# A change to a kernel

A Trainium2 kernel in raw Bass. Each change is traced through the code before it is run; then its result is given, and at the end why.

## The inputs

From the reference program:

~~~python
kernel_name = 'mk_gnn_ffn_d1_gnn_r32_0107b0'
~~~

The reference program's inputs, by name, type and shape:

~~~text
x: float32 [625, 256]
src: int32 [20000]
dst: int32 [20000]
L0_gnn_W0: float32 [512, 256]
L0_gnn_b0: float32 [256]
L0_gnn_W1: float32 [512, 256]
L0_gnn_b1: float32 [256]
L0_gnn_W2: float32 [512, 256]
L0_gnn_b2: float32 [256]
L0_gnn_Wf: float32 [1024, 256]
L0_gnn_bf: float32 [256]
L0_ffn_Wg: float32 [256, 8]
L0_ffn_bg: float32 [8]
L0_ffn_W1: float32 [8, 256, 512]
L0_ffn_b1: float32 [8, 512]
L0_ffn_W2: float32 [8, 512, 256]
L0_ffn_b2: float32 [8, 256]
~~~

## The kernel

This version passes the check below. Parts that the changes do not touch are left out, as marked.

~~~python
import concourse.bass as bass
from concourse import mybir
from contextlib import ExitStack
import numpy as np
NODES = 625
EDGES = 20000
D = 256
LEVELS = 3
EXPERTS = 8
HID = 512
EPS = 1e-5
P = 128
NT = -(-NODES // P)
NPAD = NT * P
LAST = NODES - (NT - 1) * P
KC = D // P
HC = HID // P
EP = 125
ET = EDGES // EP
# ... lines 20 to 31 stand in the diff
SLOT_TILES = MAX_TILES + AHEAD
def build(nc, x, src, dst, W, B, Wf, bf, Wg, bg, W1, b1, W2, b2, out):
    f32, f32r = mybir.dt.float32, mybir.dt.float32r
    bf16, i32, i16, u32 = mybir.dt.bfloat16, mybir.dt.int32, mybir.dt.int16, mybir.dt.uint32
    ALU = mybir.AluOpType
    ACT = mybir.ActivationFunctionType
    AX = mybir.AxisListType
    ds = bass.ds
    ys_dram = nc.dram_tensor("ys_rows", [MAX_TILES * P, D], f32, kind="Internal").ap()
    ctx = ExitStack()
    with ctx:
        def sb(name, shape, dt, scope=ctx):
            return scope.enter_context(nc.sbuf_tensor(name, shape, dt))
        def sem(name):
            return ctx.enter_context(nc.semaphore(name))
# ... lines 47 to 52 left out
        ident = sb("ident", [P, P], f32)
        ones_rowf = sb("ones_rowf", [1, P], f32)
        ones_sq = sb("ones_sq", [P, P], f32r)
# ... lines 56 to 62 left out
        newton = sb("newton", [P, NT], f32)
        iota_lo = sb("iota_lo", [P, P], i16)
        gnn = ExitStack()
# ... lines 66 to 84 stand in the diff
        ys_hi = sb("ys_hi", [P, NT, 2 * D], f32r, gnn)
        ys_lo = sb("ys_lo", [P, NT, 2 * D], f32r, gnn)
# ... lines 87 to 111 stand in the diff
        b2_bc = sb("b2_bc", [P, EXPERTS, D], f32, ffn)
        x2 = sb("x2", [P, NT, D], f32, ffn)
        x2_hi = sb("x2_hi", [P, NT, D], f32r, ffn)
        x2_lo = sb("x2_lo", [P, NT, D], f32r, ffn)
        x2_t = sb("x2_t", [P, KC, NPAD], f32, ffn)
# ... lines 117 to 148 left out
        y_back = sb("y_back", [P, NT, 2, D], f32, ffn)
        ffn.close()
        bank = [ctx.enter_context(nc.psum_tensor(f"bank{i}", [P, 512], f32)) for i in range(2)]
        cnt_ps = ctx.enter_context(nc.psum_tensor("cnt_ps", [P, 1024], f32))
        bank += [cnt_ps[:, 0:512], cnt_ps[:, 512:1024]]
        bank += [ctx.enter_context(nc.psum_tensor("bank4", [P, 512], f32))]
        g_ps = [ctx.enter_context(nc.psum_tensor(f"g_ps{i}", [P, 512], f32)) for i in range(3)]
# ... lines 156 to 161 stand in the diff
        ffn_w_in = sem("ffn_w_in")
        ffn_b_in = sem("ffn_b_in")
        consts = sem("consts")
        x_zeroed = sem("x_zeroed")
        pool_chain = sem("pool_chain")
        w_split = sem("w_split")
        b_split = sem("b_split")
# ... lines 169 to 181 stand in the diff
        xn_t_done = sem("xn_t_done")
# ... lines 183 to 194 stand in the diff
        ys_hi_done = sem("ys_hi_done")
        ys_ready = sem("ys_ready")
        z_done = sem("z_done")
# ... lines 198 to 221 left out
        out_stored = sem("out_stored")
        block = ctx.enter_context(nc.Block())
        x_rows = x[0:(NT - 1) * P, :].rearrange("(t p) d -> p t d", p=P)
# ... lines 225 to 242 stand in the diff
            for i, b in enumerate(B + [bf]):
                sp.dma_start(b_rows[i:i + 1, :], b.unsqueeze(0)).then_inc(small_in, 16)
            for l in range(LEVELS + 1):
                if l:
                    sp.wait_ge(w_split, l)
                if l < LEVELS:
                    sp.dma_start(w_stage[:, 0:2, :, :],
                                 W[l].rearrange("(h k p) d -> p h k d", h=2, k=KC)).then_inc(w_in[l], 16)
                sp.dma_start(w_stage[:, 2, :, :],
                             Wf[l * D:(l + 1) * D, :].rearrange("(k p) d -> p k d", k=KC)).then_inc(w_in[l], 16)
            sp.dma_start(wg_sb[:], Wg.rearrange("(k p) e -> p k e", k=KC)).then_inc(ffn_w_in, 16)
            sp.dma_start(bg_row[:], bg.unsqueeze(0)).then_inc(ffn_w_in, 16)
            for e in range(EXPERTS):
                sp.dma_start(w1_sb[:, e, :, :], W1[e].rearrange("(k p) h -> p k h", k=KC)).then_inc(ffn_w_in, 16)
                sp.dma_start(w2_sb[:, e, :, :], W2[e].rearrange("(k p) d -> p k d", k=HC)).then_inc(ffn_w_in, 16)
# ... lines 258 to 260 left out
            sp.wait_ge(x1_ready, NT)
            for e in range(EXPERTS):
                sp.dma_start(b1_bc[:, e, :], b1[e].partition_broadcast(P)).then_inc(ffn_b_in, 16)
            sp.dma_start(b2_bc[:], b2.rearrange("e d -> (e d)").partition_broadcast(P)
                         .rearrange("p (e d) -> p e d", e=EXPERTS)).then_inc(ffn_b_in, 16)
            sp.wait_ge(route_ready, 1)
            tiles = sp.value_load(owner_i[0:1, SLOT_TILES:SLOT_TILES + 1], min_val=MIN_TILES, max_val=MAX_TILES)
            sp.wait_ge(rows_filled, 16)
            with sp.Fori(0, tiles) as s:
                sp.wait_ge(y_ready, s + 1)
                sp.dma_start(ys_dram[ds(s * P, P), :], y_sb[:, ds(s, 1), :]).then_inc(y_stored, 16)
            for t in range(NT):
                rows = P if t < NT - 1 else LAST
                sp.wait_ge(out_ready, t + 1)
                sp.dma_start(out[t * P:t * P + rows, :], x1_sb[0:rows, t, :]).then_inc(out_stored, 16)
            sp.wait_ge(out_stored, 16 * NT)
        @block.gpsimd
        def _(pool):
            n = [0]
            def chain(ins):
                n[0] += 1
                ins.then_inc(pool_chain, 1)
                pool.wait_ge(pool_chain, n[0])
            pool.memset(x_sb[:, NT - 1, :], 0.0).then_inc(x_zeroed, 1)
            chain(pool.memset(ident[:], 0.0))
            pool.affine_select(out=ident[:], in_=ident[:], compare_op=ALU.not_equal, fill=1.0, base=0,
# ... lines 287 to 308 stand in the diff
            pool.wait_ge(small_in, 16 * (LEVELS + 1))
            chain(pool.tensor_copy(b_hi[:], b_rows[:]))
            pool.tensor_tensor(b_lo[:], b_rows[:], b_hi[:].bitcast(f32), ALU.subtract).then_inc(b_split, 1)
            def split_weights(l):
                r = l % 2
                pool.wait_ge(w_in[l], 32 if l < LEVELS else 16)
                if l >= 2:
# ... lines 316 to 323 stand in the diff
                pool.wait_ge(pool_chain, n[0])
                for i, part in parts:
                    pool.tensor_tensor(w_lo[:, r, :, i * D:(i + 1) * D], part,
                                       w_hi[:, r, :, i * D:(i + 1) * D].bitcast(f32), ALU.subtract)\
                        .then_inc(pool_chain, 1)
# ... lines 329 to 344 stand in the diff
                      allow_small_or_imprecise_dtypes=True).then_inc(ffn_consts, 1)
            pool.iota(node_id[:], pattern=[[P, NT]], base=0, channel_multiplier=1,
                      allow_small_or_imprecise_dtypes=True).then_inc(ffn_consts, 1)
            pool.iota(iota_s[:], pattern=[[1, SLOT_TILES], [0, EXPERTS]], base=0, channel_multiplier=0,
                      allow_small_or_imprecise_dtypes=True).then_inc(ffn_consts, 1)
            pool.memset(zeros_e[:], 0.0).then_inc(ffn_consts, 1)
            pool.iota(iota_slot[:], pattern=[[P, SLOT_TILES], [1, P]], base=0, channel_multiplier=0,
                      allow_small_or_imprecise_dtypes=True).then_inc(ffn_consts, 1)
# ... lines 353 to 355 left out
            pool.sem_inc(rows_stored, 1)
# ... lines 357 to 365 left out
        def _(act):
            act.wait_ge(var_ready, 1)
            act.activation(std[:], var_eps[:], ACT.Sqrt).then_inc(std_ready, 1)
            for i, (h, c) in enumerate(Z_OUT):
                act.wait_ge(ht_f_done, i + 1)
                a, b = HALVES[h]
                act.copy(ht_hi[:, c, a:b], ht_f[:, c, a:b]).then_inc(ht_hi_done, 1)
            def ys_upper(l, t):
# ... lines 374 to 392 stand in the diff
                        ys_upper(l, t)
                for i, (h, c) in enumerate(Z_OUT):
                    act.wait_ge(ht_f_done, 4 * (l + 1) + i + 1)
                    a, b = HALVES[h]
# ... lines 397 to 404 stand in the diff
                    act.wait_ge(up_done, s)
                act.copy(xt[:], gather_ps()).then_inc(xt_ready, 1)
                if s == 0:
# ... lines 408 to 410 left out
            tiles = act.value_load(owner_i[0:1, SLOT_TILES:SLOT_TILES + 1], min_val=MIN_TILES, max_val=MAX_TILES)
            with act.Fori(0, tiles) as s:
# ... lines 413 to 416 left out
                act.copy(xt[:], gather_ps()).then_inc(xt_ready, 1)
        @block.vector
        def _(dve):
            n = [0]
            def chain(ins):
                n[0] += 1
                ins.then_inc(vec, 1)
                dve.wait_ge(vec, n[0])
            def layer_norm_stats(tile_of, round_):
# ... lines 426 to 431 left out
                dve.tensor_scalar(var_eps[:], mv[:, :, 1], EPS, None, ALU.add).then_inc(var_ready, 1)
# ... lines 433 to 435 left out
                chain(dve.tensor_tensor(newton[:], newton[:], var_eps[:], ALU.mult))
                chain(dve.tensor_scalar(newton[:], newton[:], -0.5, 1.5, ALU.mult, ALU.add))
                chain(dve.tensor_tensor(rstd[:], rstd[:], newton[:], ALU.mult))
            dve.wait_ge(edges_in, 32)
            dve.tensor_single_scalar(hi_nat[:], src_nat[:], 7, ALU.arith_shift_right).then_inc(vec, 1)
            chain_after = dve.tensor_single_scalar(lo_nat[:], src_nat[:], P - 1, ALU.bitwise_and)
# ... lines 442 to 486 stand in the diff
                dve.tensor_scalar(xn[:, t, :], x_sb[:, t, :], mv[:, t, 0:1], rstd[:, t:t + 1],
                                  ALU.subtract, ALU.mult).then_inc(xn_ready, 1)
            def ht_lower(i):
                h, c = Z_OUT[i % 4]
                a, b = HALVES[h]
                dve.wait_ge(ht_hi_done, i + 1)
                dve.tensor_tensor(ht_lo[:, c, a:b], ht_f[:, c, a:b], ht_hi[:, c, a:b].bitcast(f32),
                                  ALU.subtract).then_inc(ht_ready, 1)
            def ys_lower(l, t):
                k = l * NT + t
                dve.wait_ge(ys_hi_done, k + 1)
                dve.tensor_tensor(ys_lo[:, t, :], bank[ys_bank(l, t)][:, :], ys_hi[:, t, :].bitcast(f32),
                                  ALU.subtract).then_inc(ys_ready, 1)
            for i, (h, c) in enumerate(Z_OUT):
                dve.wait_ge(xn_t_done, i + 1)
                a, b = HALVES[h]
# ... lines 503 to 537 stand in the diff
                        ys_lower(l, t)
                for i, (h, c) in enumerate(Z_OUT):
                    a, b = HALVES[h]
                    dve.wait_ge(z_done, 4 * l + i + 1)
                    dve.scalar_tensor_tensor(ht_f[:, c, a:b], bank[i][:, 0:b - a], 0.0, rdeg[:, a:b],
                                             ALU.max, ALU.mult).then_inc(ht_f_done, 1)
                    ht_lower(4 * (l + 1) + i)
            dve.wait_ge(g_done, 1)
            for t in range(NT):
                dve.tensor_tensor(x1_sb[:, t, :], g_tile(t), x_sb[:, t, :], ALU.add).then_inc(x1_ready, 1)
            dve.wait_ge(x1_ready, NT)
            layer_norm_stats(lambda t: x1_sb[:, t, :], 2)
            for t in range(NT):
                dve.tensor_scalar(x2[:, t, :], x1_sb[:, t, :], mv[:, t, 0:1], rstd[:, t:t + 1],
                                  ALU.subtract, ALU.mult).then_inc(x2_ready, 1)
# ... lines 553 to 555 left out
            for i in range(NT):
                dve.wait_ge(x2_t_ps, i + 1)
                dve.tensor_copy(x2_t[:, :, i * P:(i + 1) * P],
                                bank[i % 2][:, 0:D].rearrange("p (k s) -> p k s", k=KC)).then_inc(x2_t_ready, 1)
# ... lines 560 to 570 left out
            for k in range(2):
                last = dve.tensor_tensor(pick[:, k, :, :], iota_e[:], best_f[:, :, k:k + 1].broadcast_to((P, NT, EXPERTS)),
# ... lines 573 to 608 left out
            def add_b1(s):
                e = expert_of(s)
                dve.tensor_tensor(h_pre[:], bank[1][:, :], b1_bc[:, ds(e, 1), :], ALU.add).then_inc(pre_ready, 1)
# ... lines 612 to 615 left out
            for k in range(2):
                last = dve.tensor_tensor(slot_pick[:, k, :, :], pick[:, k, :, :], slot[:], ALU.mult)
# ... lines 618 to 620 left out
            dve.sem_inc(route_ready, 1)
# ... lines 622 to 627 left out
            with dve.Fori(0, tiles) as s:
                dve.wait_ge(t_done, s + 1)
                dve.tensor_copy(h_t[:], bank[2].rearrange("p (k s) -> p k s", k=HC)).then_inc(h_t_ready, 1)
# ... lines 631 to 646 left out
        def _(pe):
            def exact3(out_, lhs, rhs, first, last):
                (lh, ll), (rh, rl) = lhs, rhs
                pe.matmul(out_, lh, rh, start=first, stop=False, skip_group_check=True)
                pe.matmul(out_, lh, rl, start=False, stop=False, skip_group_check=True)
                return pe.matmul(out_, ll, rh, start=False, stop=last, skip_group_check=True)
            pe.wait_ge(consts, 1)
            pe.wait_ge(edge_nat_done, 2)
            for a in range(2):
                for j in range(EH):
# ... lines 657 to 673 stand in the diff
                last.then_inc(xn_t_done, 1)
            def ys_product(l, t):
                r, cols, o = l % 2, slice(t * P, (t + 1) * P), bank[ys_bank(l, t)]
                for k in range(KC):
                    exact3(o[:, :], (ht_hi[:, k, cols], ht_lo[:, k, cols]),
                           (w_hi[:, r, k, 0:2 * D], w_lo[:, r, k, 0:2 * D]), k == 0, False)
                pe.matmul(o[:, D:2 * D], row_pick[:, l, :], b_hi[:], start=False, stop=False,
                          skip_group_check=True)
                pe.matmul(o[:, D:2 * D], row_pick[:, l, :], b_lo[:], start=False, stop=True,
                          skip_group_check=True).then_inc(ys_done, 1)
            def g_product(l, t):
                r, cols = l % 2, slice(t * P, (t + 1) * P)
                for k in range(KC):
                    last = exact3(g_tile(t), (ht_hi[:, k, cols], ht_lo[:, k, cols]),
                                  (w_hi[:, r, k, 2 * D:], w_lo[:, r, k, 2 * D:]), False,
                                  l == LEVELS and k == KC - 1)
                return last
            pe.wait_ge(b_split, 2)
            for t in range(NT):
                pe.matmul(g_tile(t), row_pick[:, LEVELS, :], b_hi[:], start=t % 2 == 0, stop=False,
# ... lines 694 to 738 stand in the diff
                    for t in range(NT):
                        pe.wait_ge(ht_ready, 4 * l + (2 if t < 3 else 4))
# ... lines 741 to 764 stand in the diff
                last = g_product(LEVELS, t)
            last.then_inc(g_done, 1)
# ... lines 767 to 774 left out
            for t in range(NT):
                pe.wait_ge(x2_t_ready, t + 1)
                o = bank[4][:, t * EXPERTS:(t + 1) * EXPERTS]
                for k in range(KC):
                    pe.matmul(o, x2_t[:, k, t * P:(t + 1) * P], wg_sb[:, k, :], start=k == 0, stop=False,
                              skip_group_check=True)
# ... lines 781 to 787 left out
            def gather(s):
                pe.wait_ge(hot_ready, s + 1)
                for k in range(KC):
                    o = bank[0][:, k * P:(k + 1) * P]
                    for t in range(NT):
                        pe.matmul(o, x2_hi[:, t, k * P:(k + 1) * P], hot_slot[:, t, :], start=t == 0, stop=False,
                                  skip_group_check=True)
# ... lines 795 to 841 left out
~~~

## The check

Each version is built for the chip and then run in the instruction-level simulator with its race detector on. The run must end, and the outputs must be finite and agree with the reference within bounds. A version can fail by a data race, a semaphore race, a deadlock, NaN or inf, wrong values, a read of memory that it has not written, or a refusal by the build. The simulator fills memory that was never written with NaN and refuses most reads of bytes that still belong to an earlier tile. The race detector takes semaphore waits and drains, with what follows from them, as order. Queue order serves between TensorE's matmuls and transposes, except in the row-tile case below; on another engine it does not order a compute instruction's write after an earlier compute instruction's read, whatever the distance. It also counts as data races, when nothing orders them, two engines on one PSUM bank and 32-partition quadrant, reads included; two matmuls from different row tiles of one tiling mode into one bank and quadrant; and two Pool instructions in which different Q7 cores both read or both write the same 16 partitions, the cores being counted from each operand's start partition. A wait on an engine's compute instruction covers its earlier compute instructions. Most reads of SBUF or PSUM bytes last written under another tensor's name are refused, padding included.

## Change 1, to the kernel above

~~~diff
--- before.py
+++ after.py
@@ -20,12 +20,17 @@
 EH = 2
 EQ = ET // EH
 assert EP * ET == EDGES and EQ * EH == ET and EQ <= P
-WD = 32
-NW = NPAD // WD
-GROUPS = NT
-WPG = NW // GROUPS
-SHIFT = ET
-RING = 8
+CT = 5
+CHUNKS = ET // CT
+UNROLL = 4
+TURNS = CHUNKS // UNROLL
+WD = 48
+AW = NPAD + WD
+MAX_PASSES = -(-NODES // WD)
+KEY = 1024
+EXACT = 4096
+COVER = EXACT // (CT * EP)
+SEGMENTS = 4
 MAX_TILES = (2 * NODES + EXPERTS * (P - 1)) // P
 MIN_TILES = -(-2 * NODES // P)
 AHEAD = 3
@@ -66,19 +71,15 @@
         w_stage = sb("w_stage", [P, 3, KC, D], f32, gnn)
         w_hi = sb("w_hi", [P, 2, KC, 3 * D], f32r, gnn)
         w_lo = sb("w_lo", [P, 2, KC, 3 * D], f32r, gnn)
-        w_diff = sb("w_diff", [P, KC, D], f32, gnn)
         b_rows = sb("b_rows", [LEVELS + 1, D], f32, gnn)
         b_hi = sb("b_hi", [LEVELS + 1, D], f32r, gnn)
         b_lo = sb("b_lo", [LEVELS + 1, D], f32r, gnn)
         row_pick = sb("row_pick", [LEVELS + 1, LEVELS + 1, P], f32r, gnn)
-        a_f = sb("a_f", [P, NT, P], f32, gnn)
-        a_hi = sb("a_hi", [P, NT, NPAD], f32r, gnn)
-        a_lo = sb("a_lo", [P, NT, NPAD], f32r, gnn)
-        deg = sb("deg", [P, P], f32, gnn)
+        a_f = sb("a_f", [P, NT, AW], f32, gnn)
+        a_hi = sb("a_hi", [P, NT, AW], f32r, gnn)
         rdeg = sb("rdeg", [P, NPAD], f32, gnn)
-        dg_f = sb("dg_f", [P, P], f32, gnn)
+        dg_f = sb("dg_f", [P, NT, P], f32, gnn)
         dg_hi = sb("dg_hi", [P, NT, P], f32r, gnn)
-        dg_lo = sb("dg_lo", [P, NT, P], f32r, gnn)
         ht_f = sb("ht_f", [P, KC, NPAD], f32, gnn)
         ht_hi = sb("ht_hi", [P, KC, NPAD], f32r, gnn)
         ht_lo = sb("ht_lo", [P, KC, NPAD], f32r, gnn)
@@ -87,25 +88,28 @@
         xn = x1_sb
         src_nat = sb("src_nat", [EQ, EH, EP], i32, gnn)
         dst_nat = sb("dst_nat", [EQ, EH, EP], i32, gnn)
+        dst_chunk = sb("dst_chunk", [CHUNKS, CT * EP], i32, gnn)
         hi_nat = sb("hi_nat", [EQ, EH, EP], i32, gnn)
         lo_nat = sb("lo_nat", [EQ, EH, EP], i32, gnn)
         edge_nat = sb("edge_nat", [EQ, 2, EH, EP], f32, gnn)
-        edge_col = sb("edge_col", [EP, 2, ET], f32, gnn)
-        span = sb("span", [EQ, 2, EH], f32, gnn)
-        tile_id = sb("tile_id", [EQ, 2, EH], f32, gnn)
-        win_lo = sb("win_lo", [EQ, EH, NW], f32, gnn)
-        touch_a = sb("touch_a", [EQ, EH, NW], f32, gnn)
-        touch = sb("touch", [EQ, EH, NW], f32, gnn)
-        reach = sb("reach", [EQ, 2, EH, NW], f32, gnn)
-        reach_col = sb("reach_col", [2 * EH * NW, 1], f32, gnn)
-        reach_row = sb("reach_row", [1, 2, EH, NW], f32, gnn)
-        range_row = sb("range_row", [1, 4, NW], f32, gnn)
-        zero_row = sb("zero_row", [1, NW], f32, gnn)
-        range_i = sb("range_i", [1, 3, NW], i32, gnn)
-        iota_key = sb("iota_key", [P, NT, NPAD], i16, gnn)
-        hot_lo = sb("hot_lo", [EP, RING, P], bf16, gnn)
-        hot_key = sb("hot_key", [EP, RING, NT, WD], bf16, gnn)
-        zeros_bf = sb("zeros_bf", [1, NT * WD], bf16, gnn)
+        edge_key = sb("edge_key", [EP, ET], f32, gnn)
+        edge_rel = sb("edge_rel", [EP, 2, ET], f32, gnn)
+        edge_turn = sb("edge_turn", [EP, 2, UNROLL * CT], f32, gnn)
+        span = sb("span", [CHUNKS, 2], f32, gnn)
+        span_diag = sb("span_diag", [CHUNKS, 2, CHUNKS], f32, gnn)
+        span_bc = sb("span_bc", [P, 2, CHUNKS], f32, gnn)
+        width = sb("width", [1, CHUNKS], f32, gnn)
+        widest = sb("widest", [1, 1], f32, gnn)
+        steps = sb("steps", [1, MAX_PASSES], f32, gnn)
+        needed = sb("needed", [1, MAX_PASSES], f32, gnn)
+        covers = sb("covers", [CHUNKS, CHUNKS], f32, gnn)
+        cover_row = sb("cover_row", [1, 2], f32, gnn)
+        meta = sb("meta", [1, 2], f32, gnn)
+        meta_i = sb("meta_i", [1, 2], i32, gnn)
+        base_i = sb("base_i", [1, CHUNKS], i32, gnn)
+        iota_key = sb("iota_key", [P, NT, WD], i16, gnn)
+        hot_lo = sb("hot_lo", [EP, UNROLL * CT, P], bf16, gnn)
+        hot_key = sb("hot_key", [EP, UNROLL * CT, NT, WD], bf16, gnn)
         gnn.close()
         ffn = ExitStack()
         b1_bc = sb("b1_bc", [P, EXPERTS, HID], f32, ffn)
@@ -156,6 +160,7 @@
         def g_tile(t):
             return g_ps[t // 2][:, (t % 2) * D:(t % 2) * D + D]
         edges_in = sem("edges_in")
+        chunks_in = sem("chunks_in")
         x_in = sem("x_in")
         small_in = sem("small_in")
         w_in = [sem(f"w_in{l}") for l in range(LEVELS + 1)]
@@ -169,13 +174,16 @@
         ffn_consts = sem("ffn_consts")
         vec = sem("vec")
         edge_nat_done = sem("edge_nat_done")
-        reach_done = sem("reach_done")
+        span_ready = sem("span_ready")
+        span_ps = sem("span_ps")
+        covers_ready = sem("covers_ready")
+        covers_ps = sem("covers_ps")
         edge_t_done = sem("edge_t_done")
         edge_col_done = sem("edge_col_done")
-        reach_t_done = sem("reach_t_done")
-        reach_col_done = sem("reach_col_done")
-        reach_row_ps = sem("reach_row_ps")
-        ranges_ready = sem("ranges_ready")
+        base_ready = sem("base_ready")
+        a_zeroed = sem("a_zeroed")
+        window_moved = sem("window_moved")
+        pass_begun = sem("pass_begun")
         var_ready = sem("var_ready")
         std_ready = sem("std_ready")
         xn_ready = sem("xn_ready")
@@ -183,12 +191,13 @@
         ht_hi_done = sem("ht_hi_done")
         ht_f_done = sem("ht_f_done")
         ht_ready = sem("ht_ready")
-        pair_ready = sem("pair_ready")
-        pair_free = sem("pair_free")
-        window_done = sem("window_done")
-        window_free = sem("window_free")
-        a_hi_done = sem("a_hi_done")
-        a_lo_done = sem("a_lo_done")
+        turn_ready = sem("turn_ready")
+        hot_chunk = sem("hot_chunk")
+        chunk_free = sem("chunk_free")
+        chunk_done = sem("chunk_done")
+        a_written = sem("a_written")
+        pane_free = sem("pane_free")
+        a_complete = sem("a_complete")
         cnt_done = sem("cnt_done")
         dg_done = sem("dg_done")
         ys_done = sem("ys_done")
@@ -225,18 +234,19 @@
         HALVES = [(0, 3 * P), (3 * P, NPAD)]
         Z_OUT = [(h, c) for h in range(2) for c in range(KC)]
         def ys_bank(l, t):
-            return 4 if l == 0 or t % 2 == 0 else 0
+            return (4, 2, 3)[t % 3] if l == 0 else (4, 0)[t % 2]
+        SEG_TILES = [[0, 1], [2, 3], [4], []]
         def gather_ps():
             return bank[0][:, 0:D].rearrange("p (k s) -> p k s", k=KC)
-        def load_range(eng, w):
-            first = eng.value_load(range_i[0:1, 0, ds(w, 1)], min_val=0, max_val=ET - 1)
-            end = eng.value_load(range_i[0:1, 1, ds(w, 1)], min_val=1, max_val=ET)
-            shift = eng.value_load(range_i[0:1, 2, ds(w, 1)], min_val=1, max_val=SHIFT + NW * ET)
-            return first, end, shift
+        def passes(eng):
+            return eng.value_load(meta_i[0:1, 0:1], min_val=1, max_val=MAX_PASSES)
+        def window_start(eng, c):
+            return eng.value_load(base_i[0:1, ds(c, 1)], min_val=0, max_val=NPAD)
         @block.sync
         def _(sp):
             sp.dma_start(dst_nat[:], dst.rearrange("(j q e) -> q j e", j=EH, e=EP)).then_inc(edges_in, 16)
             sp.dma_start(src_nat[:], src.rearrange("(j q e) -> q j e", j=EH, e=EP)).then_inc(edges_in, 16)
+            sp.dma_start(dst_chunk[:], dst.rearrange("(c e) -> c e", c=CHUNKS)).then_inc(chunks_in, 16)
             sp.wait_ge(x_zeroed, 1)
             sp.dma_start(x_sb[:, 0:NT - 1, :], x_rows).then_inc(x_in, 16)
             sp.dma_start(x_sb[0:LAST, NT - 1, :], x[(NT - 1) * P:NODES, :]).then_inc(x_in, 16)
@@ -287,22 +297,18 @@
                                pattern=[[-1, P]], channel_multiplier=1).then_inc(consts, 1)
             pool.iota(iota_lo[:], pattern=[[1, P]], base=0, channel_multiplier=0,
                       allow_small_or_imprecise_dtypes=True).then_inc(consts, 1)
-            pool.iota(win_lo[:], pattern=[[0, EH], [WD, NW]], base=0, channel_multiplier=0,
+            pool.iota(iota_key[:], pattern=[[KEY, NT], [1, WD]], base=0, channel_multiplier=0,
                       allow_small_or_imprecise_dtypes=True).then_inc(consts, 1)
-            pool.iota(tile_id[:, 0, :], pattern=[[EQ, EH]], base=1, channel_multiplier=1,
+            pool.iota(steps[:], pattern=[[WD, MAX_PASSES]], base=0, channel_multiplier=0,
                       allow_small_or_imprecise_dtypes=True).then_inc(consts, 1)
-            pool.iota(tile_id[:, 1, :], pattern=[[-EQ, EH]], base=ET, channel_multiplier=-1,
-                      allow_small_or_imprecise_dtypes=True).then_inc(consts, 1)
-            pool.iota(iota_key[:], pattern=[[NPAD, NT], [1, NPAD]], base=0, channel_multiplier=0,
-                      allow_small_or_imprecise_dtypes=True).then_inc(consts, 1)
-            pool.memset(zeros_bf[:], 0.0).then_inc(consts, 1)
-            pool.memset(zero_row[:], 0.0).then_inc(consts, 1)
             pool.memset(ones_rowf[:], 1.0).then_inc(consts, 1)
             pool.memset(ones_sq[:].bitcast(f32), 1.0).then_inc(consts, 1)
             pool.memset(ones_bf[:], 1.0).then_inc(consts, 1)
             chain(pool.memset(tri_bf[:], 0.0))
             pool.affine_select(out=tri_bf[:], in_=tri_bf[:], compare_op=ALU.is_ge, fill=1.0, base=0,
                                pattern=[[-1, P]], channel_multiplier=1).then_inc(consts, 1)
+            pool.memset(a_f[:], 0.0).then_inc(a_zeroed, 1)
+            pool.memset(a_hi[:].bitcast(f32), 0.0).then_inc(a_zeroed, 1)
             pool.wait_ge(consts, 1)
             pool.tensor_copy(row_pick[:], ident[0:LEVELS + 1, 0:LEVELS + 1].unsqueeze(2)
                              .broadcast_to((LEVELS + 1, LEVELS + 1, P))).then_inc(b_split, 1)
@@ -316,8 +322,8 @@
                     pool.wait_ge(z_done if l - 2 < LEVELS else g_done, 4 * (l - 1))
                 parts = [(2, w_stage[:, 2, :, :])]
                 if l < LEVELS:
-                    chain(pool.tensor_tensor(w_diff[:], w_stage[:, 0, :, :], w_stage[:, 1, :, :], ALU.subtract))
-                    parts = [(0, w_stage[:, 1, :, :]), (1, w_diff[:]), (2, w_stage[:, 2, :, :])]
+                    chain(pool.tensor_tensor(w_stage[:, 0, :, :], w_stage[:, 0, :, :], w_stage[:, 1, :, :], ALU.subtract))
+                    parts = [(0, w_stage[:, 1, :, :]), (1, w_stage[:, 0, :, :]), (2, w_stage[:, 2, :, :])]
                 for i, part in parts:
                     pool.tensor_copy(w_hi[:, r, :, i * D:(i + 1) * D], part).then_inc(pool_chain, 1)
                     n[0] += 1
@@ -329,16 +335,7 @@
                     n[0] += 1
                 pool.wait_ge(pool_chain, n[0])
                 pool.sem_inc(w_split, 1)
-            def split_group(g):
-                pool.wait_ge(a_hi_done, WPG * (g + 1))
-                pool.tensor_tensor(a_lo[:, :, g * P:(g + 1) * P], a_f[:],
-                                   a_hi[:, :, g * P:(g + 1) * P].bitcast(f32), ALU.subtract).then_inc(a_lo_done, 1)
-            split_weights(0)
-            for g in range(GROUPS):
-                split_group(g)
-                if g == 0:
-                    split_weights(1)
-            for l in range(2, LEVELS + 1):
+            for l in range(LEVELS + 1):
                 split_weights(l)
             pool.wait_ge(x1_ready, NT)
             pool.iota(iota_e[:], pattern=[[0, NT], [1, EXPERTS]], base=0, channel_multiplier=0,
@@ -374,19 +371,31 @@
                 n = l * NT + t
                 act.wait_ge(ys_done, n + 1)
                 act.copy(ys_hi[:, t, :], bank[ys_bank(l, t)][:, :]).then_inc(ys_hi_done, 1)
-            act.sem_inc(window_free, 2)
-            for g in range(GROUPS):
-                if g >= 1:
-                    act.wait_ge(a_lo_done, g)
-                with act.Fori(0, WPG // 2) as i:
-                    for half in range(2):
-                        act.wait_ge(window_done, i * 2 + (g * WPG + half + 1))
-                        pane = bank[half][:, 0:NT * WD].rearrange("p (n w) -> p n w", n=NT)
-                        act.copy(a_f[:, :, ds(i * (2 * WD) + half * WD, WD)], pane)
-                        act.copy(a_hi[:, :, ds(i * (2 * WD) + (g * P + half * WD), WD)], pane)\
-                            .then_inc(a_hi_done, 1)
-                        act.drain().then_inc(window_free, 1)
-                ys_upper(0, g)
+            def write_turn(turn, g):
+                for c in range(UNROLL):
+                    pane = bank[c % 2][:, 0:NT * WD].rearrange("p (n w) -> p n w", n=NT)
+                    start = window_start(act, g * UNROLL + c)
+                    act.wait_ge(chunk_done, turn * UNROLL + (c + 1))
+                    act.copy(a_f[:, :, ds(start, WD)], pane).then_inc(a_written, 1)
+                    act.copy(a_hi[:, :, ds(start, WD)], pane).then_inc(pane_free, 1)
+            act.wait_ge(a_zeroed, 2)
+            act.wait_ge(base_ready, 1)
+            act.sem_inc(a_written, 1)
+            act.sem_inc(pane_free, 2)
+            for i in range(SEGMENTS):
+                with act.Fori(i * TURNS // SEGMENTS, (i + 1) * TURNS // SEGMENTS) as g:
+                    write_turn(g, g)
+                if i:
+                    for t in SEG_TILES[i - 1]:
+                        ys_upper(0, t)
+            n_passes = passes(act)
+            with act.If(n_passes > 1):
+                with act.Fori(1, n_passes) as v:
+                    act.wait_ge(base_ready, v + 1)
+                    act.sem_inc(pass_begun, 1)
+                    with act.Fori(0, TURNS) as g:
+                        write_turn(v * TURNS + g, g)
+            act.drain().then_inc(a_complete, 1)
             for l in range(LEVELS):
                 if l:
                     for t in range(NT):
@@ -397,8 +406,6 @@
                     act.copy(ht_hi[:, c, a:b], ht_f[:, c, a:b]).then_inc(ht_hi_done, 1)
             act.wait_ge(var_ready, 2)
             act.activation(std[:], var_eps[:], ACT.Sqrt).then_inc(std_ready, 1)
-            for i in range(KC * NT):
-                pass
             for s in range(2):
                 act.wait_ge(gathered, s + 1)
                 if s:
@@ -442,45 +449,39 @@
             n[0] += 1
             chain(chain_after)
             dve.tensor_copy(edge_nat[:, 0, :, :], lo_nat[:]).then_inc(edge_nat_done, 1)
-            dve.scalar_tensor_tensor(edge_nat[:, 1, :, :], hi_nat[:], float(NPAD), dst_nat[:], ALU.mult, ALU.add)\
+            dve.scalar_tensor_tensor(edge_nat[:, 1, :, :], hi_nat[:], float(KEY), dst_nat[:], ALU.mult, ALU.add)\
                 .then_inc(edge_nat_done, 1)
-            dve.wait_ge(consts, 6)
-            for j in range(EH):
-                dve.tensor_reduce(span[:, 0, j:j + 1], dst_nat[:, j, :], AX.X, ALU.min)
-                last = dve.tensor_reduce(span[:, 1, j:j + 1], dst_nat[:, j, :], AX.X, ALU.max)
-            chain(last)
-            for j in range(EH):
-                last = dve.tensor_scalar(touch_a[:, j, :], win_lo[:, j, :], span[:, 1, j:j + 1], None, ALU.is_le)
-            chain(last)
-            for j in range(EH):
-                dve.tensor_scalar(touch[:, j, :], win_lo[:, j, :], float(WD), span[:, 0, j:j + 1],
-                                  ALU.add, ALU.is_gt).then_inc(vec, 1)
-                n[0] += 1
-            dve.wait_ge(vec, n[0])
-            chain(dve.tensor_tensor(touch[:], touch[:], touch_a[:], ALU.mult))
-            for k in range(2):
-                for j in range(EH):
-                    dve.tensor_scalar(reach[:, k, j, :], touch[:, j, :], tile_id[:, k, j:j + 1], None, ALU.mult)\
-                        .then_inc(reach_done, 1)
+            dve.wait_ge(chunks_in, 16)
+            chain(dve.tensor_reduce(span[:, 0:1], dst_chunk[:], AX.X, ALU.min))
+            chain(dve.tensor_reduce(span[:, 1:2], dst_chunk[:], AX.X, ALU.max))
+            dve.wait_ge(consts, 1)
+            for i in range(2):
+                dve.tensor_scalar(span_diag[:, i, :], ident[0:CHUNKS, 0:CHUNKS], span[:, i:i + 1], None, ALU.mult)\
+                    .then_inc(span_ready, 1)
             dve.wait_ge(edge_t_done, 1)
-            dve.tensor_copy(edge_col[:], bank[0][0:EP, 0:2 * ET].rearrange("p (a t) -> p a t", a=2)).then_inc(edge_col_done, 1)
-            dve.wait_ge(reach_t_done, 1)
-            dve.tensor_reduce(reach_col[:], bank[1][0:2 * EH * NW, 0:EQ], AX.X, ALU.max).then_inc(reach_col_done, 1)
-            dve.wait_ge(reach_row_ps, 1)
-            chain(dve.tensor_copy(reach_row[:], bank[4][0:1, 0:2 * EH * NW]
-                                  .rearrange("p (k j w) -> p k j w", k=2, j=EH)))
-            first, end, shift, count = (range_row[:, i, :] for i in range(4))
-            chain(dve.tensor_tensor(end, reach_row[:, 0, 0, :], reach_row[:, 0, 1, :], ALU.max))
-            chain(dve.tensor_tensor(first, reach_row[:, 1, 0, :], reach_row[:, 1, 1, :], ALU.max))
-            chain(dve.tensor_scalar(first, first, -1.0, float(ET), ALU.mult, ALU.add))
-            chain(dve.tensor_scalar(first, first, float(ET - 1), None, ALU.min))
-            chain(dve.scalar_tensor_tensor(end, first, 1.0, end, ALU.add, ALU.max))
-            chain(dve.tensor_tensor(count, end, first, ALU.subtract))
-            dve.wait_ge(consts, 8)
-            chain(dve.tensor_tensor_scan(shift, count, zero_row[:], 0.0, ALU.add, ALU.add))
-            chain(dve.tensor_tensor(shift, shift, end, ALU.subtract))
-            chain(dve.tensor_scalar(shift, shift, float(SHIFT), None, ALU.add))
-            dve.tensor_copy(range_i[:], range_row[:, 0:3, :]).then_inc(ranges_ready, 1)
+            cols = bank[0][0:EP, 0:2 * ET].rearrange("p (a t) -> p a t", a=2)
+            dve.tensor_copy(edge_rel[:, 0, :], cols[:, 0, :]).then_inc(edge_col_done, 1)
+            dve.tensor_copy(edge_key[:], cols[:, 1, :]).then_inc(edge_col_done, 1)
+            dve.wait_ge(span_ps, 1)
+            chain(dve.tensor_copy(span_bc[:], bank[1][:, 0:2 * CHUNKS].rearrange("p (a c) -> p a c", a=2)))
+            def set_windows():
+                dve.tensor_tensor(edge_rel[:, 1, :].rearrange("p (c i) -> p c i", i=CT),
+                                  edge_key[:].rearrange("p (c i) -> p c i", i=CT),
+                                  span_bc[0:EP, 0, :].unsqueeze(2).broadcast_to((EP, CHUNKS, CT)), ALU.subtract)
+                dve.tensor_copy(base_i[:], span_bc[0:1, 0, :]).then_inc(base_ready, 1)
+            chain(dve.tensor_tensor(width[:], span_bc[0:1, 1, :], span_bc[0:1, 0, :], ALU.subtract))
+            chain(dve.tensor_reduce(widest[:], width[:], AX.X, ALU.max))
+            dve.wait_ge(consts, 4)
+            chain(dve.tensor_scalar(needed[:], steps[:], widest[:], None, ALU.is_le))
+            chain(dve.tensor_reduce(meta[:, 0:1], needed[:], AX.X, ALU.add))
+            chain(dve.tensor_scalar(covers[:], span_bc[0:CHUNKS, 0, :], span[:, 1:2], None, ALU.is_le))
+            dve.scalar_tensor_tensor(covers[:], span_bc[0:CHUNKS, 0, :], span[:, 0:1], covers[:],
+                                     ALU.is_ge, ALU.mult).then_inc(covers_ready, 1)
+            dve.wait_ge(covers_ps, 1)
+            chain(dve.tensor_reduce(cover_row[:, 0:1], bank[1][0:1, 128:128 + CHUNKS], AX.X, ALU.max))
+            chain(dve.tensor_scalar(meta[:, 1:2], cover_row[:, 0:1], float(COVER), None, ALU.is_gt))
+            chain(dve.tensor_copy(meta_i[:], meta[:]))
+            set_windows()
             dve.wait_ge(x_in, 32)
             layer_norm_stats(lambda t: x_sb[:, t, :], 1)
             for t in range(NT):
@@ -503,35 +504,47 @@
                 dve.tensor_copy(ht_f[:, c, a:b], bank[i][:, 0:b - a]).then_inc(ht_f_done, 1)
             for i in range(4):
                 ht_lower(i)
-            def degree(g):
-                cols = slice(g * P, (g + 1) * P)
-                dve.wait_ge(cnt_done, g + 1)
-                dve.tensor_scalar(deg[:], cnt_ps[:, cols], 1.0, None, ALU.max).then_inc(vec, 1)
-                dve.tensor_tensor(dg_f[:], cnt_ps[:, cols], ident[:], ALU.mult).then_inc(vec, 1)
-                n[0] += 2
-                dve.wait_ge(vec, n[0])
-                dve.reciprocal(rdeg[:, cols], deg[:]).then_inc(vec, 1)
-                n[0] += 1
-                chain(dve.tensor_copy(dg_hi[:, g, :], dg_f[:]))
-                chain(dve.tensor_tensor(dg_lo[:, g, :], dg_f[:], dg_hi[:, g, :].bitcast(f32), ALU.subtract))
-                dve.sem_inc(dg_done, 1)
-            dve.wait_ge(ranges_ready, 1)
-            dve.wait_ge(edge_col_done, 1)
-            for g in range(GROUPS):
-                with dve.Fori(g * WPG, (g + 1) * WPG) as w:
-                    first_t, end_t, shift_t = load_range(dve, w)
-                    with dve.Fori(first_t, end_t) as t:
-                        pair = dve.snap(shift_t + t)
-                        place = dve.snap(pair & (RING - 1))
-                        dve.wait_ge(pair_free, pair)
-                        dve.tensor_scalar(hot_lo[:, ds(place, 1), :], iota_lo[0:EP, :], edge_col[:, 0, ds(t, 1)],
-                                          None, ALU.is_equal)
-                        dve.tensor_scalar(hot_key[:, ds(place, 1), :, :], iota_key[0:EP, :, ds(w * WD, WD)],
-                                          edge_col[:, 1, ds(t, 1)], None, ALU.is_equal).then_inc(pair_ready, 1)
-                ys_lower(0, g)
-                if g:
-                    degree(g - 1)
-            degree(GROUPS - 1)
+            def hot_turn(turn, g):
+                dve.tensor_copy(edge_turn[:], edge_rel[:, :, ds(g * (UNROLL * CT), UNROLL * CT)])\
+                    .then_inc(turn_ready, 1)
+                dve.wait_ge(turn_ready, turn + 1)
+                for c in range(UNROLL):
+                    dve.wait_ge(chunk_free, turn * UNROLL + (c + 1))
+                    for i in range(c * CT, (c + 1) * CT):
+                        dve.tensor_scalar(hot_lo[:, i, :], iota_lo[0:EP, :], edge_turn[:, 0, i:i + 1], None,
+                                          ALU.is_equal)
+                        last = dve.tensor_scalar(hot_key[:, i, :, :], iota_key[0:EP], edge_turn[:, 1, i:i + 1],
+                                                 None, ALU.is_equal)
+                    last.then_inc(hot_chunk, 1)
+                dve.wait_ge(hot_chunk, turn * UNROLL + UNROLL)
+            dve.wait_ge(base_ready, 1)
+            dve.wait_ge(edge_col_done, 2)
+            for i in range(SEGMENTS):
+                with dve.Fori(i * TURNS // SEGMENTS, (i + 1) * TURNS // SEGMENTS) as g:
+                    hot_turn(g, g)
+                if i:
+                    for t in SEG_TILES[i - 1]:
+                        ys_lower(0, t)
+            n_passes = passes(dve)
+            with dve.If(n_passes > 1):
+                with dve.Fori(1, n_passes) as v:
+                    dve.wait_ge(a_written, v * CHUNKS + 1)
+                    dve.tensor_scalar(span_bc[:, 0, :], span_bc[:, 0, :], float(WD), float(NPAD),
+                                      ALU.add, ALU.min).then_inc(window_moved, 1)
+                    dve.wait_ge(window_moved, v)
+                    set_windows()
+                    dve.wait_ge(base_ready, v + 1)
+                    dve.sem_inc(pass_begun, 1)
+                    with dve.Fori(0, TURNS) as g:
+                        hot_turn(v * TURNS + g, g)
+            dve.wait_ge(cnt_done, 1)
+            cnt = cnt_ps[:, 0:NPAD]
+            dve.tensor_tensor(dg_f[:], cnt.rearrange("p (t m) -> p t m", t=NT),
+                              ident[:].unsqueeze(1).broadcast_to((P, NT, P)), ALU.mult).then_inc(dg_done, 1)
+            dve.tensor_scalar(rdeg[:], cnt, 1.0, None, ALU.max).then_inc(dg_done, 1)
+            dve.wait_ge(dg_done, 2)
+            dve.tensor_copy(dg_hi[:], dg_f[:]).then_inc(dg_done, 1)
+            chain(dve.reciprocal(rdeg[:], rdeg[:]))
             for l in range(LEVELS):
                 if l:
                     for t in range(NT):
@@ -657,17 +670,20 @@
                     o = a * ET + j * EQ
                     last = pe.transpose(bank[0][0:EP, o:o + EQ], edge_nat[:, a, j, :], ident[0:EQ, 0:EQ])
             last.then_inc(edge_t_done, 1)
-            pe.wait_ge(reach_done, 2 * EH)
-            pe.transpose(bank[1][0:2 * EH * NW, 0:EQ], reach[:].rearrange("q k j w -> q (k j w)"),
-                         ident[0:EQ, 0:EQ]).then_inc(reach_t_done, 1)
-            pe.wait_ge(reach_col_done, 1)
-            pe.transpose(bank[4][0:1, 0:2 * EH * NW], reach_col[:], ident[0:2 * EH * NW, 0:2 * EH * NW])\
-                .then_inc(reach_row_ps, 1)
+            pe.wait_ge(consts, 6)
+            pe.wait_ge(span_ready, 2)
+            pe.matmul(bank[1][:, 0:2 * CHUNKS], ones_sq[0:CHUNKS, :].bitcast(f32),
+                      span_diag[:].rearrange("q a c -> q (a c)"), start=True, stop=True).then_inc(span_ps, 1)
+            pe.wait_ge(covers_ready, 1)
+            pe.matmul(bank[1][:, 128:128 + CHUNKS], ones_sq[0:CHUNKS, :].bitcast(f32), covers[:],
+                      start=True, stop=True).then_inc(covers_ps, 1)
             pe.wait_ge(edge_t_done, 1)
             for i, (h, c) in enumerate(Z_OUT):
                 a, b = HALVES[h]
                 if i == 0:
-                    pe.wait_ge(edge_col_done, 1)
+                    pe.wait_ge(edge_col_done, 2)
+                if i == 1:
+                    pe.wait_ge(base_ready, 1)
                 for t in range(a // P, b // P):
                     pe.wait_ge(xn_ready, t + 1)
                     last = pe.transpose(bank[i][:, t * P - a:(t + 1) * P - a], xn[:, t, c * P:(c + 1) * P], ident[:])
@@ -694,45 +710,55 @@
                           skip_group_check=True)
                 pe.matmul(g_tile(t), row_pick[:, LEVELS, :], b_lo[:], start=False, stop=False,
                           skip_group_check=True)
-            pe.wait_ge(consts, 12)
-            pe.wait_ge(ranges_ready, 1)
+            def sum_turn(turn, g):
+                for c in range(UNROLL):
+                    pane = bank[c % 2][:, 0:NT * WD]
+                    start = window_start(pe, g * UNROLL + c)
+                    pe.wait_ge(pane_free, turn * UNROLL + (c + 1))
+                    pe.wait_ge(hot_chunk, turn * UNROLL + (c + 1))
+                    for i in range(c * CT, (c + 1) * CT):
+                        last = pe.matmul(pane, hot_lo[:, i, :], hot_key[:, i, :, :].rearrange("p n w -> p (n w)"),
+                                         start=i == c * CT, stop=False, skip_group_check=True)
+                    last.then_inc(chunk_free, 1)
+                    pe.wait_ge(a_written, turn * UNROLL + (c + 1))
+                    pe.matmul(pane, ident[:], a_f[:, :, ds(start, WD)], start=False, stop=True,
+                              skip_group_check=True).then_inc(chunk_done, 1)
+            pe.wait_ge(consts, 8)
+            pe.wait_ge(base_ready, 1)
+            pe.wait_ge(a_zeroed, 2)
             pe.wait_ge(ht_f_done, 4)
-            pe.sem_inc(pair_free, SHIFT + RING - 1)
-            pe.sem_inc(pair_ready, SHIFT - 1)
-            for g in range(GROUPS):
-                with pe.Fori(g * (WPG // 2), (g + 1) * (WPG // 2)) as w2:
-                    for half in range(2):
-                        w = w2 * 2 + half
-                        pane = bank[half][:, 0:NT * WD]
-                        first_t, end_t, shift_t = load_range(pe, w)
-                        pe.wait_ge(window_free, w + 1)
-                        pe.matmul(pane, zeros_bf[:, 0:P], zeros_bf[:], start=True, stop=False, skip_group_check=True)
-                        with pe.Fori(first_t, end_t) as t:
-                            pair = pe.snap(shift_t + t)
-                            place = pe.snap(pair & (RING - 1))
-                            pe.wait_ge(pair_ready, pair)
-                            pe.matmul(pane, hot_lo[:, ds(place, 1), :].rearrange("p a m -> p (a m)"),
-                                      hot_key[:, ds(place, 1), :, :].rearrange("p a n w -> p (a n w)"),
-                                      start=False, stop=False, skip_group_check=True).then_inc(pair_free, 1)
-                        pe.matmul(pane, zeros_bf[:, 0:P], zeros_bf[:], start=False, stop=True,
-                                  skip_group_check=True).then_inc(window_done, 1)
-                if g == 0:
+            pe.sem_inc(chunk_free, UNROLL)
+            for i in range(SEGMENTS):
+                with pe.Fori(i * TURNS // SEGMENTS, (i + 1) * TURNS // SEGMENTS) as g:
+                    sum_turn(g, g)
+                if i == 0:
                     pe.wait_ge(w_split, 1)
                     pe.wait_ge(ht_ready, 4)
-                if g:
-                    pe.wait_ge(ys_ready, g)
-                ys_product(0, g)
-                g_product(0, g)
-                cols = slice(g * P, (g + 1) * P)
-                pe.wait_ge(a_lo_done, g + 1)
-                if g:
-                    pe.wait_ge(dg_done, g)
-                for u in range(NT):
-                    pe.matmul(cnt_ps[:, cols], ones_sq[:], a_hi[:, u, cols], start=u == 0, stop=False,
-                              skip_group_check=True)
-                    last = pe.matmul(cnt_ps[:, cols], ones_sq[:], a_lo[:, u, cols], start=False,
-                                     stop=u == NT - 1, skip_group_check=True)
+                for t in SEG_TILES[i]:
+                    if t >= 3:
+                        pe.wait_ge(ys_ready, t - 2)
+                    ys_product(0, t)
+            n_passes = passes(pe)
+            with pe.If(n_passes > 1):
+                with pe.Fori(1, n_passes) as v:
+                    pe.wait_ge(base_ready, v + 1)
+                    pe.sem_inc(pass_begun, 1)
+                    with pe.Fori(0, TURNS) as g:
+                        sum_turn(v * TURNS + g, g)
+            large = pe.value_load(meta_i[0:1, 1:2], min_val=0, max_val=1)
+            pe.wait_ge(a_complete, 1)
+            pe.wait_ge(ys_ready, NT)
+            parts = [slice(0, 512), slice(512, NPAD)]
+            def degrees(ones, a_t):
+                for cols in parts:
+                    for u in range(NT):
+                        last = pe.matmul(cnt_ps[:, cols], ones, a_t[:, u, cols], start=u == 0, stop=u == NT - 1,
+                                         skip_group_check=True)
                 last.then_inc(cnt_done, 1)
+            with pe.If(large > 0):
+                degrees(ones_sq[:].bitcast(f32), a_f)
+            with pe.Else():
+                degrees(ones_sq[:], a_hi)
             for l in range(LEVELS):
                 if l:
                     pe.wait_ge(w_split, l + 1)
@@ -741,24 +767,32 @@
                         if t >= 2:
                             pe.wait_ge(ys_ready, l * NT + t - 1)
                         ys_product(l, t)
-                    for t in range(NT):
-                        g_product(l, t)
-                if l == 0:
-                    pe.wait_ge(dg_done, GROUPS)
-                for i, (h, c) in enumerate(Z_OUT):
-                    a, b = HALVES[h]
-                    o = bank[i]
-                    m = slice(c * P, (c + 1) * P)
-                    ms = slice(D + c * P, D + (c + 1) * P)
-                    for u in range(NT):
-                        if i == 0:
-                            pe.wait_ge(ys_ready, l * NT + (u + 1 if l == 0 else max(u + 1, NT - 1)))
-                        exact3(o[:, 0:b - a], (ys_hi[:, u, m], ys_lo[:, u, m]),
-                               (a_hi[:, u, a:b], a_lo[:, u, a:b]), u == 0, False)
-                    for j in range(a // P, b // P):
-                        last = exact3(o[:, j * P - a:(j + 1) * P - a], (ys_hi[:, j, ms], ys_lo[:, j, ms]),
-                                      (dg_hi[:, j, :], dg_lo[:, j, :]), False, j == b // P - 1)
-                    last.then_inc(z_done, 1)
+                for t in range(NT):
+                    g_product(l, t)
+                def z_sums(y_parts, a_t, dg_t):
+                    for i, (h, c) in enumerate(Z_OUT):
+                        a, b = HALVES[h]
+                        o = bank[i]
+                        m = slice(c * P, (c + 1) * P)
+                        ms = slice(D + c * P, D + (c + 1) * P)
+                        for u in range(NT):
+                            if i == 0:
+                                pe.wait_ge(ys_ready, l * NT + (u + 1 if l == 0 else max(u + 1, NT - 1)))
+                            for y in y_parts:
+                                pe.matmul(o[:, 0:b - a], y[:, u, m], a_t[:, u, a:b], start=u == 0 and y is y_parts[0],
+                                          stop=False, skip_group_check=True)
+                        if l == 0 and i == 0:
+                            pe.wait_ge(dg_done, 3)
+                        for j in range(a // P, b // P):
+                            for y in y_parts:
+                                last = pe.matmul(o[:, j * P - a:(j + 1) * P - a], y[:, j, ms], dg_t[:, j, :],
+                                                 start=False, stop=j == b // P - 1 and y is y_parts[-1],
+                                                 skip_group_check=True)
+                        last.then_inc(z_done, 1)
+                with pe.If(large > 0):
+                    z_sums([ys_hi[:].bitcast(f32), ys_lo[:].bitcast(f32)], a_f, dg_f)
+                with pe.Else():
+                    z_sums([ys_hi, ys_lo], a_hi, dg_hi)
             pe.wait_ge(w_split, LEVELS + 1)
             for t in range(NT):
                 pe.wait_ge(ht_ready, 4 * LEVELS + (2 if t < 3 else 4))
~~~

### Trace

1. The hunks, in order.
- Constants: CT=5, CHUNKS=32, UNROLL=4, TURNS=8, WD=48, AW=688, MAX_PASSES=14, KEY=1024, COVER=6, SEGMENTS=4; ET=160, EQ=80.
- SBUF: `w_diff`, `a_lo`, `deg`, `dg_lo` go; `a_f`, `a_hi` become [128,5,688]; `dg_f` [128,5,128].
- SBUF: window and range tiles replaced by `dst_chunk`, `edge_key`, `edge_rel`, `edge_turn`, `span*`, `covers`, `meta*`, `base_i`; `hot_lo`, `hot_key` get 20 slots.
- Semaphores renamed and added.
- `ys_bank` for l=0 cycles banks 4, 2, 3; `passes`, `window_start` load registers.
- SP: one more DMA, `dst_chunk`, on `chunks_in`.
- Pool: fewer `consts` increments, memsets of `a_f` and `a_hi`, in-place weight difference, `split_group` removed.
- ACT: `write_turn` copies banks 0/1 into `a_f`, `a_hi` at a register offset.
- DVE: span, `covers`, `meta`, `set_windows`, `hot_turn`, one degree block.
- PE: span and cover matmuls into bank 1, `sum_turn`, `degrees`, `z_sums` under `If`/`Else`.

2. Does `consts` still match its waits? Increments: ident 1, `iota_lo` 2, `iota_key` 3, `steps` 4, `ones_rowf` 5, `ones_sq` 6, `ones_bf` 7, `tri_bf` 8. `dve.wait_ge(consts, 4)` precedes the read of `steps` and covers both iotas. `pe.wait_ge(consts, 6)` covers `ones_sq`, and 8 is the total. All values are reachable.

3. Bank 1 in the prologue. PE writes columns 0:64 (`span_ps`). DVE waits `span_ps` and copies under `chain`. PE writes 128:160 after `covers_ready`, which a later DVE instruction raises. DVE reduces 128:160 after `covers_ps`. The `xn` transposes into bank 1 wait `base_ready` 1, raised later by DVE. Bank 0 waits `edge_col_done` 2. Both banks are handed over by waits.

4. Is `set_windows` ordered against `edge_key`? The lines on DVE are:
- `dve.tensor_copy(edge_key[:], cols[:, 1, :]).then_inc(edge_col_done, 1)`
- `dve.wait_ge(span_ps, 1)`
- `chain(dve.tensor_copy(span_bc[:], ...))`

The chain waits on a later DVE instruction, which covers the earlier copy. The write of `edge_rel[:, 1, :]` has no increment, but `base_i`'s copy behind it raises `base_ready`, and `dve.wait_ge(base_ready, 1)` stands before the first `hot_turn`. `meta_i` is chained before that copy, so PE and ACT reach it through `base_ready` 1. In `covers`, the second instruction reads and rewrites the tile after a chained first write.

5. `hot_turn`, DVE. Turn 0: `edge_turn` is copied from columns 0:20, `turn_ready` reaches 1. `chunk_free` starts at 4 from `pe.sem_inc(chunk_free, UNROLL)`, so waits 1..4 pass. Turn 1, c=0 waits for 5, which is PE's first `last.then_inc(chunk_free, 1)`, the last reader of slots 0..4. Turn 7, c=3 waits for 32 = 4+28, chunk 27, the previous user of slots 15..19. The rewrite of `edge_turn` follows `dve.wait_ge(hot_chunk, turn * UNROLL + UNROLL)`, which orders it after all reads. `edge_rel` is rewritten in pass v after the same wait.

6. The panes. Chunk n uses bank n%2, since UNROLL is even. PE waits `pane_free` ≥ n+1. The preset is 2, so for n=2 the value 3 is ACT's second copy of chunk 0, the last reader of bank 0. For n=31 the value 32 is chunk 29, bank 1. For n=0, ACT's `sem_inc(pane_free, 2)` lets it pass, and `pe.wait_ge(ht_f_done, 4)` has freed banks 0..3. ACT reads a pane after `chunk_done` ≥ n+1. ACT holds bank n%2 while PE fills the other bank.

7. `a_f` is read by PE and rewritten by ACT. PE reads window n after `a_written` ≥ n+1. With the preset 1, that is ACT's write of window n−1. ACT writes window n after `chunk_done` n+1, carried by that same reading matmul. Both directions close. The memsets are covered by `a_zeroed` 2 on both engines. `start` ≤ 640 gives 640+48 = 688 = AW, in bounds.

8. `a_hi` windows of successive chunks may overlap: is the write after write ordered? ACT's copy of chunk n raises `pane_free` to n+3. Before its copy of chunk n+1, ACT has waited only on `chunk_done` n+2. PE raised that after `pane_free` ≥ n+2 (`a_hi` copy of chunk n−1) and `a_written` ≥ n+2 (`a_f` copy of chunk n). The `a_hi` copy of chunk n is issued after that `a_f` copy and is covered by neither wait. The removed `act.drain()` stood here, on disjoint windows. Consecutive chunks overlap whenever their minima are under 48 apart: about 20 apart if `dst` is sorted, near 0 otherwise. Only the ScalarE queue lies between the two writes. The Trainium skill, PSUM page, calls that queue strict FIFO, which is issue order. The check denies queue order to a write after a read and does not name a write after a write. The passing code is no guide, and this point stays open.

9. Extra passes. `dve.wait_ge(a_written, v * CHUNKS + 1)` waits for ACT's last `a_f` copy of the previous pass. That copy follows ACT's and PE's last `window_start` loads of `base_i`, through `chunk_done`. The new `base_i` reaches both by `base_ready` v+1. `span_bc` is rewritten after its readers, covered by `base_ready`, and read after `window_moved`. `pass_begun` is never waited on in the printed lines. Shifted keys: key = 1024·hi + dst − base. Offsets lie between −640 and 624 and never alias another tile's 0..47, since 1024−640 > 47. Clamped windows at 640 add zeros.

10. Segments and deadlock. PE runs `ys_product` 0,1 after segment 0, then 2,3 after segment 1, with t=3 waiting `ys_ready` 1. ACT does `ys_upper` 0,1 after its segment 1, which needs only PE's segment 1, and DVE follows with `ys_lower`. Tile 4 waits `ys_ready` 2, the last user of bank 2. No cycle forms. ACT copies tile t+1 while DVE reads tile t, in different banks.

11. `degrees` writes `cnt_ps`, banks 2 and 3, after `ys_ready` NT and `a_complete`. Each part fits one bank and starts its own group. DVE reads after `cnt_done`. In `z_sums` at l=0, bank 2 is written at i=2, after `pe.wait_ge(dg_done, 3)` at i=0, which covers both reads. `rdeg` is chained before its use. Each branch pair increments equally. Counts up to COVER·625 = 3750 stay under EXACT, otherwise the fp32 branch runs.

12. Pool. The in-place subtract follows `w_in[l]` and is chained. The next DMA into `w_stage` waits on `w_split`. Space: removed `a_lo` 12.8 KB, `iota_key` 6.4 KB, `w_diff`, `dg_lo`; added `a_f` +11 KB, hot tiles +10 KB. The net growth is small, and the total cannot be formed. Whether the builder accepts a strided fp32 moving operand at a register offset and an fp32 matmul inside a bf16 group, the Trainium skill does not say.

13. Weighing. No fault is certain. Counts, banks and bounds close on printed waits. The riskiest access is the pair of overlapping `a_hi` copies on ScalarE (step 8), held only by queue order. If write after write on one engine needs a wait, a data race comes first. The neighbouring `a_f` copy is closed by `pe.wait_ge(a_written, ...)` with `chunk_done`. The forecast is a pass, with that race as the main alternative.

Verdict before the run: it passes the check (chance of passing: 55 in 100).

### Result

The version failed with a data race.

~~~text
RaceCondition: Single-core race (core 0)
WRITE(a_hi) without proper synchronization with prior op WRITE(a_hi) which is Activation instruction #7, but this WRITE is only synchronized with Activation instructions through #6.
Prior Instruction I-312 : ACT TensorCopy out=[dt.float32r@a_hi_set:R[Activation_tmp_313][[3440, 128], [688, 5], [1, 48]]] in=[dt.float32@bank0_set:[[512, 128], [1, 240]]]  update:S[pane_free]++1
Current Instruction I-336 : ACT TensorCopy out=[dt.float32r@a_hi_set:R[Activation_tmp_337][[3440, 128], [688, 5], [1, 48]]] in=[dt.float32@bank1_set:[[512, 128], [1, 240]]]  update:S[pane_free]++1
~~~

## Trying a fix

Step 8 found it. Activation #7 is chunk 0's `a_hi` copy (I-312, bank0); chunk 1's copy (I-336, bank1) is ordered only through #6, chunk 0's `a_f` copy. Before each `a_hi` copy, ACT must wait for the preceding one's `pane_free` increment.

~~~diff
--- before.py
+++ after.py
@@ -378,4 +378,5 @@
                     act.wait_ge(chunk_done, turn * UNROLL + (c + 1))
                     act.copy(a_f[:, :, ds(start, WD)], pane).then_inc(a_written, 1)
+                    act.wait_ge(pane_free, turn * UNROLL + (c + 2))
                     act.copy(a_hi[:, :, ds(start, WD)], pane).then_inc(pane_free, 1)
             act.wait_ge(a_zeroed, 2)
~~~

Chunk k now waits for `pane_free` k+2: the preset 2 plus k earlier `a_hi` copies, all issued already by ACT, so no deadlock arises. The count also continues across extra passes, and no tile or semaphore is added. The same wait orders successive increments of `pane_free`. The `a_f` copies were already ordered through PE. What remains is a later fault hidden by this stop, such as the branches, the mixed matmul groups or unprinted lines; a pass is more likely. Chance of passing: 74 in 100.

The patched version passed the check.

The run confirms that the added `pane_free` wait removes the race and that no later fault stops the check; the patched version was not run on a chip. The patch cures the fault: each `a_hi` copy now starts after the previous one has completed. It orders two such copies even where their windows are disjoint. The extra passes call the same `write_turn`, and the printed lines show no other place to mend.

## Why change 1 failed

The check's text and the message decide the case: waits and drains give order, the text grants queue order to TensorE's matmuls and transposes except in its row-tile case, and the message shows that it does not serve for two writes on ScalarE. In the passing kernel, disjoint windows and an `act.drain()` after each pair of copies protected `a_hi`.

Order matters for the value: the later pane includes the earlier counts through `a_f`, so it must land last. The Trainium skill, PSUM page, calls the ScalarE queue strict FIFO, but the race detector does not take that as order between these two writes.

The trace in hindsight. Step 8 found the pair, then left the point open because the check "does not name a write after a write". Step 13 turned that silence into the verdict: "The forecast is a pass, with that race as the main alternative." The unchecked assumption was that ScalarE queue order might serve for two writes. The write after a read is one stated case, not the whole rule. The removed `act.drain()` and the overlapping windows were both printed, and step 8 cited both.

Step 12 has one false figure: it lists `iota_key` 6.4 KB as removed, but the tile stays at about 0.5 KB and frees 5.9 KB. It also omits the growth of `dg_f` by 2 KB, of `a_hi` by about 1 KB, and the new `dst_chunk` of 2.5 KB; its 12.8, 11 and 10 KB are correct. Step 7 holds for `a_f`.

To carry over. When a change lets two instructions of one engine other than TensorE write bytes that can overlap, check for each destination tile that a wait or drain covers the earlier write before the later one. A wait on an instruction issued before that earlier write does not cover it.
